# A change to a kernel

A Trainium2 kernel in raw Bass for eight cores. Each change is traced through the code before it is run; then its result is given, and at the end why.

## The inputs

From the reference program:

~~~python
kernel_name = 'mk_vit_tower_d1_tok_img256_r4_ca8fe8'
~~~

The reference program's inputs, by name, type and shape, before any split over the cores:

~~~text
x: float32 [16, 1, 224, 224]
L0_tok_W: float32 [64, 64]
L0_tok_b: float32 [64]
L0_attn_Wk: float32 [64, 64]
L0_attn_Wq: float32 [64, 64]
L0_attn_Wv: float32 [64, 64]
L0_attn_Wlr: float32 [64, 1]
L0_attn_blr: float32 [1]
L0_attn_Ws: float32 [2, 64, 64]
L0_attn_bs: float32 [2, 64]
L0_ffn_ln1_w: float32 [64]
L0_ffn_ln2_w: float32 [64]
L0_ffn_wq: float32 [64, 64]
L0_ffn_wk: float32 [32, 64]
L0_ffn_wv: float32 [32, 64]
L0_ffn_wo: float32 [64, 64]
L0_ffn_router_w: float32 [8, 64]
L0_ffn_w1: float32 [8, 170, 64]
L0_ffn_w2: float32 [8, 64, 170]
L0_ffn_w3: float32 [8, 170, 64]
~~~

## The kernel

This version passes the check below. Parts that the changes do not touch are left out, as marked.

~~~python
from contextlib import ExitStack
import numpy as np
import concourse.bass as bass
from concourse import mybir
F32 = mybir.dt.float32
F32R = mybir.dt.float32r
BF16 = mybir.dt.bfloat16
ALU = mybir.AluOpType
ACT = mybir.ActivationFunctionType
AX = mybir.AxisListType
IMAGES = 16
CORES = 8
OWN = IMAGES // CORES
SIDE = 28
TOK = SIDE * SIDE
TP = 112
NT = TOK // TP
D = 64
PATCH = 8
NH, NKV, HD = 4, 2, 16
# ... lines 21 to 28 left out
HALF = IMAGES * TOK // 2
WIDE = 512
GROUP_W = [WIDE] * (HALF // WIDE) + [HALF % WIDE]
GROUPS = len(GROUP_W)
GROUP_AT = [sum(GROUP_W[:g]) for g in range(GROUPS)]
CHUNK = 128
BANK = 512
# ... lines 36 to 44 left out
C_ID = 0
C_MEAN = C_ID + 128
C_LESS0 = C_MEAN + 128
C_HALF = C_LESS0 + D
# ... lines 49 to 53 left out
C_DEN = C_PAIR + PAIRS * 128
C_FOLD = C_DEN + 128
C_LOW64 = C_FOLD + 64
# ... lines 57 to 59 left out
C_ALL = C_RANK + NT * NE
F_TOK, F_KV, F_W1, F_W1T, F_KT, F_COLS = 0, D, 3 * D, 4 * D, 5 * D, 7 * D
F_BTOK, F_B0, F_B1, F_BLR, F_WLR = range(F_COLS, F_COLS + 5)
F_ALL = F_COLS + 5
def shape_constants():
# ... lines 65 to 67 left out
    for out in range(3):
        for r in range(128):
            part, d = (r % 64) // 16, r % 16
            src = (out * 2 + r // 64) * HD + d
            low = part % 2 if out < 2 else part // 2
            c[src, (C_SELL if low else C_SELH) + out * 128 + r] = 1
# ... lines 74 to 80 left out
    c[:, C_FOLD:C_FOLD + 64] = np.concatenate([np.eye(64), np.eye(64)])
# ... lines 82 to 89 left out
    for f in range(1, D):
        c[f, C_LESS0 + f] = 1
        c[0, C_LESS0 + f] = -1
# ... lines 93 to 99 left out
class Steps:
# ... lines 101 to 104 left out
    def link(self, ins):
        self.n += 1
        ins.then_inc(self.sem, 1)
        self.eng.wait_ge(self.sem, self.base + self.n)
def vit_block(nc, A):
    ctx = ExitStack()
    with ctx:
        def sb(name, shape, dt=F32):
            return ctx.enter_context(nc.sbuf_tensor(name, shape, dt))
        def sem(name):
            return ctx.enter_context(nc.semaphore(name))
        con = sb("con", [128, C_ALL])
# ... lines 117 to 121 left out
        ident = con[:, C_ID:C_ID + 128]
# ... lines 123 to 129 left out
        NV = NKV * HD
        NA = 2 * QK
# ... lines 132 to 139 left out
        wmh = sb("wmh", [128, 2 * PAIRS * PAIR_W], F32R)
        wml = sb("wml", [128, 2 * PAIRS * PAIR_W], F32R)
        w2 = sb("w2", [128, 3 * PAIRS, D])
        wo = sb("wo", [128, D])
        gacc = sb("gacc", [128, 2, D + 1])
# ... lines 145 to 151 stand in the diff
        x1_pair = sb("x1_pair", [TP, NT, OWN, D])
        h_of = [h_all[:, i, :, :] for i in range(OWN)]
        x1_of = [x1_pair[:, :, i, :] for i in range(OWN)]
        each = lambda name, shape, dt=F32: [sb(f"{name}_{i}", shape, dt) for i in range(OWN)]
        rows = [TP, NT, D]
# ... lines 157 to 166 left out
        def first(name, shape):
            return first_room.enter_context(nc.sbuf_tensor(name, shape, F32))
        wide = lambda name: first(name, [128, WIDE])
        fraw = first("fraw", [128, F_ALL])
        w_tok = first("w_tok", [128, 128])[:]
        w_z1, w_kw1, w_kmv, w_w1t, w_turn = [first(n, [128, D])[:] for n in ("w_z1", "w_kw1", "w_kmv", "w_w1t", "w_turn")]
        w_w1 = fraw[:, F_W1:F_W1 + D]
        halves = [slice(a, a + D) for a in (0, D)]
        fmean = first("fmean", [128, 1])
        bias_tok = first("bias_tok", [128, 1])
        half_bias = first("half_bias", [128, 3])
        x1f = first("x1f", [128, HALF])
        eps_ln = first("eps_ln", [128, 1])
        hsq, logv, rs1 = [[wide(f"{n}_{k}") for k in range(2)] for n in ("hsq", "logv", "rs1")]
        error, dz2f, dsum, dz1f = [wide(n) for n in ("error", "dz2f", "dsum", "dz1f")]
        si2, t2, si2m, u2 = [wide(n) for n in ("si2", "t2", "si2m", "u2")]
        alr_rows = first("alr_rows", [128, 2 * HALF // CHUNK])
        si1, u1 = [[wide(f"{n}_{k}") for k in range(2)] for n in ("si1", "u1")]
        t1, si1m = wide("t1"), wide("si1m")
        xs_rows = [first(f"xs_rows{k}", [128, 2 * WIDE // CHUNK, 2 * D]) for k in range(2)]
        dz_rows = first("dz_rows", [128, 2 * WIDE // CHUNK, 2 * D])
        mraw = first("mraw", [128, 2 * PAIRS * PAIR_W])
        own_mid = [first(f"own_mid{i}", rows) for i in range(OWN)]
        own_sq = [first(f"own_sq{i}", rows) for i in range(OWN)]
        first_room.close()
        h2, x2 = each("h2", rows), each("x2", rows)
# ... lines 193 to 195 left out
        sq2 = sb("sq2", rows)
# ... lines 197 to 206 left out
        xc, sg = [early_each(n, rows) for n in ("xc", "sg")]
        sq = sg
        xd = early_each("xd", [TP, NT, 2, D])
        xh, xs, qkh, qkl = [[early(f"{n}_{i}", [r, TOK], F32R) for i in range(OWN)]
                            for n, r in (("xh", 128), ("xs", 128), ("qkh", QK), ("qkl", QK))]
# ... lines 212 to 220 left out
        P = ctx.enter_context(nc.psum_tensor("P", [128, 8, BANK], F32))
        B_DZ, B_Z1, B_KMV, B_Z2, B_DA, B_XS = 0, 2, 3, 4, 5, 6
        GRAD_AT = BANK // 2
# ... lines 224 to 245 left out
        signals = {
# ... lines 247 to 249 left out
            "later_loaded": "each of LATER_LOADS has landed",
            "pool_set": "Pool: one memset done (Pool's own order)",
            "first_set": "Pool: the memsets that the first stage reads are done",
            "set_done": "Pool: the remaining memsets are done",
            "dve_steps": "DVE: one step of a chain of dependent DVE instructions done",
            "bias_ps": "PE: mean of the patch bias",
            "fold_w_ps": "PE: both layers' weights folded with the key projection",
            "less0_ps": "PE: Wk with feature 0's row taken off the others",
            "centre_ready": "DVE: centred patch weights and bias",
            "fw_ready": "DVE: the folded first-pass weights",
            "masks_ready": "DVE: selection, identity and causal mask copies",
            "high_parts": "ACT: high part of weight block n (SPLIT)",
            "weights_split": "DVE: low part of weight block n (SPLIT)",
# ... lines 263 to 289 left out
            "xs_turned": "PE: tokens (odd counts), silu of layer 1 (even counts) turned to rows",
            "xs_saved": "ACT: those rows in SBUF",
            "alr_ready": "ACT: tanh of the learning-rate logits",
            "dz_turned": "PE: a layer's gradient turned to rows",
            "dz_saved": "DVE: those rows times the learning rate",
            "grad_ps": "PE: group g added to the weight gradients",
            "gsum_ready": "DVE: gradient sums in SBUF",
            "gfold_ps": "PE: weight and bias gradients",
            "nws_ready": "DVE: updated weights and biases",
            "wz_ps": "PE: Wq times layer 1's new weights",
            "wz_pair_ready": "DVE: the same, block diagonal for two images",
            "w1_pair_ready": "DVE: layer 2's new weights, block diagonal",
            "query_ps": "PE: queries",
            "recall1_ps": "PE: layer 1's pre-activation",
            "recall_silu1": "ACT: its silu",
            "a1_ready": "DVE: layer 1's output",
            "recall2_ps": "PE: layer 2's pre-activation",
            "recall_silu2": "ACT: its silu",
            "recalled": "DVE: layer 2's output",
            "recalled_ps": "PE: the same turned to token rows",
            "qx_zero": "Pool: rows below the queries zeroed, then the normalised inputs x2",
# ... lines 311 to 313 left out
            "mxt_ps": "PE: a chunk's maxima as rows",
# ... lines 315 to 321 left out
            "den_ps": "PE: each head's sum on all its rows",
# ... lines 323 to 334 left out
            "xmh_ready": "ACT: its high part",
            "xm_ready": "DVE: high | low parts",
# ... lines 337 to 340 left out
            "wt_ps": "PE: the same turned to rows",
            "wth_ready": "ACT: their high part",
            "wts_ready": "DVE: high | low parts",
# ... lines 344 to 347 left out
            "bw_ps": "PE: a pair's routing weights on its rows",
# ... lines 349 to 352 left out
            "fold_ps": "PE: both experts of each pair summed, token rows",
# ... lines 354 to 356 left out
        S = {name: sem(name) for name in signals}
# ... lines 358 to 367 left out
        in_prepare = {
            "xd_ps": "PE: the same turned to features",
            "xh_ready": "ACT: its high part",
            "xs_ready": "DVE: high | low parts",
# ... lines 372 to 374 left out
            "qkh_ready": "ACT: its high part",
            "qkl_ready": "DVE: its low part",
            "v_high": "ACT: a key head's values, product of the high parts",
            "v_saved": "DVE: the values",
            "spread0_ps": "PE: chunk 0 of two heads' rows",
            "spread1_ps": "PE: chunk 1 of two heads' rows",
            "rows0_ready": "chunk 0 of those rows in SBUF",
            "rows1_ready": "chunk 1 of those rows in SBUF",
# ... lines 383 to 395 left out
        XT_BANK = B_DZ
        QUERY_BANK = [B_Z1, B_KMV]
        def spread_rows(eng, copy, i, o, c):
            dst, first, b = kx[i] if o == 2 else qx[i], 0 if o == 2 else 2 * o, spread_bank(i, o) + c
            eng.wait_ge(SP[i][f"spread{c}_ps"], o + 1)
            copy(dst[0:64, first, tok_cols(c)], P[0:64, b, 0:width(c)])
            copy(dst[0:64, first + 1, tok_cols(c)],
                 P[64:128, b, 0:width(c)]).then_inc(SP[i][f"rows{c}_ready"], 1)
        block = ctx.enter_context(nc.Block())
        D_AFTER, D_ROUTER = 2, 23
        SPLIT = [(araw[:, 0:NA], wah[:], wal[:], 0), (araw[:, NA:], wv[:, 0:NV], wv[:, NV:], 0),
                 (rraw[:], wr[:, 0:NB], wr[:, NB:], 1)]
# ... lines 408 to 413 stand in the diff
                       (rraw[0:64, :], A["router"]), (rraw[64:128, :], A["router"]),
                       (lnw[0:64, :], A["lnw"]), (lnw[64:128, :], A["lnw"]),
                       (mraw[0:64], A["w13"]), (mraw[64:128], A["w13"]), (w2[:], A["w2"]), (wo[:], A["wo"]))
        @block.sync
        def _(sp):
# ... lines 419 to 426 left out
            for dst, src in LATER_LOADS:
                sp.dma_start(dst, src).then_inc(S["later_loaded"], 16)
            for i in range(OWN):
                for c, (t0, t1) in enumerate(CHUNKS):
# ... lines 431 to 434 left out
        def _(pool):
# ... lines 436 to 438 left out
            settings = [(wz_pair[:], 0.0), (w1_pair[:], 0.0), (xs_rows[0][:, :, 0:1], 1.0), (xs_rows[1][:, :, 0:1], 1.0), (wt[:], 0.0)]
# ... lines 440 to 449 left out
            half = con[0:TP, C_HALF:C_HALF + NT]
            for i in range(OWN):
                pool.wait_ge(S["own_var"], i + 1)
                stats = st[i]
                nc.gpsimd.tensor_tensor(stats[:, 3, :], stats[:, 2, :], half, ALU.pow).then_inc(S["own_rstd"], 1)
            def rstd(stats, asked, given, count):
                pool.wait_ge(asked, count)
                nc.gpsimd.tensor_tensor(stats[:, 3, :], stats[:, 2, :], half, ALU.pow).then_inc(given, 1)
# ... lines 458 to 462 left out
            def prepare(i):
                if i:
# ... lines 465 to 469 left out
                    for k in range(OWN):
                        scale = st[k][:, 3, :].unsqueeze(2).broadcast_to(rows)
# ... lines 472 to 478 left out
            def scores(i):
                for n, (kb, q0, q1) in enumerate(PIECES):
# ... lines 481 to 501 left out
            def experts(j):
                for n in range(27):
                    if n % 3 == 2 and n > 2:
                        g = n // 3 - 1
                        c, p = g // PAIRS, g % PAIRS
                        w, cols = width(c), tok_cols(c)
# ... lines 508 to 514 left out
                        before = zz[:, 0, 0:w] if p == 1 else zacc[:, cols]
                        ins = nc.gpsimd.tensor_tensor(zacc[:, cols], before, zz[:, g % 2, 0:w], ALU.add)
                        ins.then_inc(S["z_added"], 2 if p == 1 else 1)
# ... lines 518 to 521 left out
        def _(pe):
            mm = nc.tensor.matmul
            def transposes(src, rows, b, ready):
                for c, (t0, t1) in enumerate(CHUNKS):
                    for t in range(t0, t1):
                        last = nc.tensor.transpose(P[0:rows, b + c, (t - t0) * TP:(t - t0 + 1) * TP],
                                                   src(t), ident[0:TP, 0:TP])
                    last.then_inc(ready, 1)
            pe.wait_ge(S["loaded"], 16 * len(FIRST_LOADS))
            pe.wait_ge(S["first_set"], 1)
            mm(P[:, 4, 0:1], con[:, C_MEAN:C_MEAN + 128], fraw[:, F_BTOK:F_BTOK + 1],
               start=True, stop=True).then_inc(S["bias_ps"], 1)
# ... lines 534 to 541 stand in the diff
                last.then_inc(ready, 1)
            def own_tokens(i):
                pe.wait_ge(S["own_in"], 32)
                if OWN_FROM + i >= 2:
                    pe.wait_ge(S["log_ready"], OWN_FROM + i - 1)
                tiled(OWN_BANK[i], lambda t: own[:, i * TOK + t * TP:i * TOK + (t + 1) * TP], tokw[:], S["own_ps"])
            def product(bank, weights, moving, g, first=True, last=True):
                return mm(P[:, bank, 0:GROUP_W[g]], weights, moving, start=first, stop=last)
# ... lines 550 to 556 left out
            def variances(g):
# ... lines 558 to 562 left out
                product(4 + g % 4, con[:, C_MEAN:C_MEAN + 128], hsq[g % 2][:, 0:GROUP_W[g]], g).then_inc(S["var_ps"], 1)
            pe.wait_ge(S["centre_ready"], 1)
            centred(0)
            for g in range(GROUPS):
                if g + 1 < GROUPS:
# ... lines 568 to 573 left out
            def same_half(bank, weights, moving, g, first, last):
                for r in halves:
                    ins = mm(P[r, bank, 0:GROUP_W[g]], weights(r), moving[r, :], start=first, stop=last)
                return ins
            def other_half(bank, weights, moving, g, first, last):
                for k, r in enumerate(halves):
                    ins = mm(P[halves[1 - k], bank, 0:GROUP_W[g]], weights[r, :], moving[r, :], start=first, stop=last)
                return ins
            def to_rows(src, g, banks, at, weights, turned_back):
                for j in range(GROUP_W[g] // CHUNK):
                    for k, r in enumerate(halves):
                        for c in halves:
                            tok = slice(j * CHUNK + c.start, j * CHUNK + c.stop)
                            last = mm(P[c, banks[k], at + j * D:at + (j + 1) * D], src[r, tok], weights(r),
# ... lines 588 to 601 stand in the diff
            pe.wait_ge(S["x1f_ready"], GROUPS - 2)
            other_half(B_Z1, w_z1, x1f[:, cols_of(0)], 0, True, True).then_inc(S["z1_ps"], 1)
            for g in range(GROUPS + 1):
                if g < GROUPS:
                    x, s1 = x1f[:, cols_of(g)], si1[g % 2][:, 0:GROUP_W[g]]
                    if g >= 1:
                        pe.wait_ge(S["curve2"], 3 * g - 1)
                    else:
                        pe.wait_ge(S["log_ready"], GROUPS)
# ... lines 611 to 613 left out
                        pe.wait_ge(S["xt_saved"], 2)
                    if g >= 2:
                        pe.wait_ge(S["dsum_ready"], g - 1)
                if g < GROUPS:
                    other_half(B_Z2, w_kw1, x, g, True, False).then_inc(S["early_ps"], 1)
# ... lines 619 to 643 stand in the diff
                if g + 1 < GROUPS:
                    pe.wait_ge(S["curve1"], 3 * g + 2)
                    other_half(B_Z1, w_z1, x1f[:, cols_of(g + 1)], g + 1, True, True).then_inc(S["z1_ps"], 1)
                if g < GROUPS:
# ... lines 648 to 666 stand in the diff
            pe.wait_ge(S["nws_ready"], 1)
            mm(P[:, 0, 0:D], wq_t[:], nws[0:D, 0, 0:D], start=True, stop=True).then_inc(S["wz_ps"], 1)
            weights_split = S["weights_split"]
            def recall():
                pe.wait_ge(S["wz_pair_ready"], 1)
                for c in range(2):
                    mm(P[:, 4 + c, 0:width(c)], wz_pair[:], xt[:, tok_cols(c)], start=True, stop=True).then_inc(S["recall1_ps"], 1)
                pe.wait_ge(S["w1_pair_ready"], 1)
                for c in range(2):
                    pe.wait_ge(S["a1_ready"], c + 1)
                    mm(P[:, 6 + c, 0:width(c)], w1_pair[:], recall_t[:, tok_cols(c)], start=True,
                       stop=True).then_inc(S["recall2_ps"], 1)
                for c, (t0, t1) in enumerate(CHUNKS):
                    pe.wait_ge(S["recalled"], c + 1)
                    for t in range(t0, t1):
                        last = nc.tensor.transpose(P[0:TP, 4 + c, (t - t0) * 128:(t - t0 + 1) * 128],
                                                   recall_t[:, t * TP:(t + 1) * TP], ident)
# ... lines 684 to 689 left out
            def prepare(i):
# ... lines 691 to 695 left out
                if not i:
                    pe.wait_ge(weights_split, len(SPLIT))
                for c in range(2):
                    pe.wait_ge(S["xs_ready"], c + 1)
                    for k in range(2):
                        for w in (wah, wal):
                            last = mm(P[0:QK, qk_bank(i, c) + k, 0:width(c)], w[:, k * QK:(k + 1) * QK],
                                      xs[i][:, tok_cols(c)], start=(w is wah), stop=(w is wal))
# ... lines 704 to 706 left out
                for t in range(NT):
                    last = mm(P[0:TP, b + 2, t * 2 * NV:(t + 1) * 2 * NV], xs[i][:, t * TP:(t + 1) * TP], wv[:],
# ... lines 709 to 711 left out
                for o in range(3):
                    for c in range(2):
# ... lines 714 to 718 left out
                        if o == 2:
                            pe.wait_ge(S[f"rows{c}_ready"], 1)
                        bank = spread_bank(i, o) + c
                        mm(P[:, bank, 0:width(c)], sel[0:QK, o, :], qkh[i][:, tok_cols(c)], start=True, stop=False)
                        mm(P[:, bank, 0:width(c)], sel[0:QK, 3 + o, :], qkl[i][:, tok_cols(c)], start=False,
                           stop=True).then_inc(S[f"spread{c}_ps"], 1)
                    yield
            def maxima(i):
# ... lines 727 to 731 left out
                for qt in range(NT):
                    for h in range(NH):
                        for k0, k1 in key_chunks(qt):
# ... lines 735 to 739 left out
                            last = mm(flat[0:TP, o + k0:o + k0 + wide], qx[i][:, h, qt * TP:(qt + 1) * TP],
                                      kx[i][:, h // 2, k0:k0 + wide], start=True, stop=diag >= k1)
                            if diag < k1:
                                last = mm(flat[0:TP, o + diag:o + k1], idb[:],
# ... lines 744 to 747 left out
            def shift(i):
                pe.wait_ge(S["max_ready"], i + 1)
                if not i:
                    for c in range(2):
                        pe.wait_ge(SP[1][f"rows{c}_ready"], 3)
                for c, (t0, t1) in enumerate(CHUNKS):
                    for t in range(t0, t1):
                        last = mm(P[64:96, SHIFT_BANK[i] + c, (t - t0) * TP:(t - t0 + 1) * TP], mx[i][:, t, :],
                                  ident[0:TP, 0:TP], start=True, stop=True)
                    last.then_inc(S["mxt_ps"], 1)
                yield
            def scores(i):
                if i:
                    pe.wait_ge(S["exp_done"], 22)
                def weights(n):
                    kb, q0, q1 = PIECES[n]
                    for hp in range(2):
# ... lines 765 to 770 left out
                        for j in range(2):
                            first_q = min(q0, q1 - LEAST)
                            last = mm(P[0:TP, (m % 2) * 2 + j, 0:q1 - first_q], kx[i][:, hp, kb * TP:(kb + 1) * TP],
                                      qx[i][:, 2 * hp + j, first_q:q1], start=True, stop=True)
                        last.then_inc(S["st_ps"], 1)
                def values(n):
# ... lines 777 to 781 left out
                    for h in range(NH):
                        last = mm(P[32 * h:32 * h + 32, 6 + c, q0 - 448 * c:q1 - 448 * c], v1[i][:, kb, h // 2, :],
# ... lines 784 to 827 left out
            def experts(j):
                def up(n):
                    c, p, k = n // 12, n // 3 % 4, n % 3
                    m = TAIL_W if k == 2 else MAIN
                    for b, ready, freed in ((2, "h1_ps", "silu_done"), (4, "h3_ps", "hh_ready")):
# ... lines 833 to 845 left out
                        for w in (wmh, wml):
                            last = mm(P[0:m, b + n % 2, 0:width(c)], w[:, o:o + m], xm[j][:, tok_cols(c)],
                                      start=(w is wmh), stop=(w is wml))
                        last.then_inc(S[ready], 1)
                def down(g):
# ... lines 851 to 857 left out
                    mm(P[:, 7, 0:w], selp[:, p, :], wts[j][:, tok_cols(c)], start=True,
# ... lines 859 to 864 left out
                    for e in range(2):
                        mm(P[64 * e:64 * e + 64, 6, 0:w], w2[:, 3 * p + e, :], hh[:, g % 2, e, 0:w], start=True,
                           stop=False)
                    for e in range(2):
                        last = mm(P[64 * e:64 * e + 64, 6, 0:w], w2[64 * e:64 * e + TAIL, 3 * p + 2, :],
# ... lines 870 to 877 left out
            def finish(j):
                for c, (t0, t1) in enumerate(CHUNKS):
# ... lines 880 to 885 left out
                    for t in range(t0, t1):
                        last = mm(fold_out(end, c, t - t0), zacc[:, t * TP:(t + 1) * TP],
                                  con[:, C_FOLD:C_FOLD + 64], start=True, stop=not end)
                    if end:
                        pe.wait_ge(S["z_ready"], 8 * OWN)
                        for t in range(t1 - t0):
                            last = mm(fold_out(end, c, t), zz[:, 1, t * TP:(t + 1) * TP],
                                      con[:, C_FOLD:C_FOLD + 64], start=False, stop=True)
# ... lines 894 to 897 left out
        def _(act):
            copy = lambda out, in_: nc.scalar.activation(out, in_, ACT.Copy)
            def evacuate(dst, rows, b, ps, ready, i, per, n, S=S):
                for c in range(2):
                    act.wait_ge(S[ps], i * per + n + c)
                    copy(dst[0:rows, tok_cols(c)], P[0:rows, b + c, 0:width(c)]).then_inc(S[ready], 1)
# ... lines 904 to 907 left out
            def curve(dst, bank, func, bias, scale, w):
                return nc.scalar.activation(dst[:, 0:w], P[:, bank, 0:w], func, bias=bias, scale=scale)
            def row_tiles(at, w):
                return P[:, B_XS:B_XS + 2, at:at + w // 2].rearrange("p h (j f) -> p h j f", f=D)
            def rows_saved(dst, first, at, w, n, skip=0):
                act.wait_ge(S["xs_turned"], n)
                m = w // CHUNK
                rows = dst[:, 0:2 * m, first + skip:first + D].rearrange("p (h j) f -> p h j f", h=2)
                copy(rows, row_tiles(at, w)[:, :, :, skip:]).then_inc(S["xs_saved"], 1)
            def squares(g):
                act.wait_ge(S["hc_ps"], g + 1)
                curve(hsq[g % 2], g % 4, ACT.Square, bias_tok[:], 1.0, GROUP_W[g]).then_inc(S["hsq_ready"], 1)
            def high_part(n):
                raw, high, low, ln = SPLIT[n]
                if n == 0:
                    act.wait_ge(S["later_loaded"], 16 * len(LATER_LOADS))
                nc.scalar.activation(high, raw, ACT.Copy, scale=lnw[:, ln:ln + 1]).then_inc(S["high_parts"], 1)
            act.wait_ge(S["centre_ready"], 1)
            b_0, b_1 = fraw[:, F_B0:F_B0 + 1], fraw[:, F_B1:F_B1 + 1]
            squares(0)
            for g in range(GROUPS):
                w = GROUP_W[g]
                if g + 1 < GROUPS:
# ... lines 931 to 934 left out
                curve(logv[g % 2], 4 + g % 4, ACT.Ln, eps_ln[:], 1.0, w).then_inc(S["log_ready"], 1)
# ... lines 936 to 940 left out
            def layer1(g):
                w, k = GROUP_W[g], g % 2
                act.wait_ge(S["z1_ps"], g + 1)
                curve(si1[k], B_Z1, ACT.Silu, b_0, 1.0, w).then_inc(S["curve1"], 1)
                if g >= 1:
                    act.wait_ge(S["slope1"], g)
                curve(t1, B_Z1, ACT.Tanh, half_bias[:, 0:1], 0.5, w).then_inc(S["curve1"], 1)
                act.wait_ge(S["curve1"], 3 * g + 1)
                nc.scalar.activation(si1m[:, 0:w], si1[k][:, 0:w], ACT.Copy, bias=-1.0).then_inc(S["curve1"], 1)
# ... lines 950 to 974 stand in the diff
                        act.wait_ge(S[given], c + 1)
                        nc.scalar.activation(silu_t[:, tok_cols(c)], P[:, bank + c, 0:width(c)], ACT.Silu,
                                             bias=nws[:, layer, D:D + 1]).then_inc(S[done], 1)
                yield
            def memory(i):
# ... lines 980 to 1009 left out
            def shift(i):
                act.wait_ge(S["mxt_ps"], 2 * i + 1)
                for h in range(NH):
                    nc.scalar.activation(qx[i][64:96, h, tok_cols(0)], P[64:96, SHIFT_BANK[i], 0:width(0)], ACT.Copy,
                                         scale=con[64:96, C_MAXROW + h:C_MAXROW + h + 1]
                                         ).then_inc(S["mrow_act"], 1)
                yield
            def scores(i):
                for n, (kb, q0, q1) in enumerate(PIECES):
# ... lines 1019 to 1036 left out
            def after(i):
                for c in range(2):
                    cols = tok_cols(c)
                    act.wait_ge(S["den_ps"], 2 * i + c + 1)
                    nc.scalar.activation(yn[:, cols], P[:, DEN_BANK[i] + c, 0:width(c)], ACT.Ln).then_inc(S["den_log"], 1)
                    act.wait_ge(S["den_log"], 2 * i + c + 1)
                    nc.scalar.activation(yn[:, cols], yn[:, cols], ACT.Exp, scale=-1.0).then_inc(S["rden_ready"], 1)
# ... lines 1044 to 1057 left out
            def experts(j):
                for n in range(26):
                    if n < 24:
# ... lines 1061 to 1065 left out
                        nc.scalar.activation(su[0:r, n % 2, 0:w], P[0:r, 2 + n % 2, 0:w],
                                             ACT.Silu).then_inc(S["silu_done"], 1)
# ... lines 1068 to 1077 left out
        def _(dve):
# ... lines 1079 to 1083 left out
            def variance(src, centre, var, link, st, sq, xc=None):
                if centre:
                    link(V.reduce_sum(st[:, 0, :], src, axis=AX.X))
                    link(V.scalar_tensor_tensor(xc, over_tiles(st[:, 0, :]), -1.0 / D, src, ALU.mult, ALU.add))
# ... lines 1088 to 1090 left out
                V.tensor_scalar(st[:, 2, :], st[:, 5, :], 1.0 / D, EPS_LN if centre else EPS_RMS, ALU.mult,
                                ALU.add).then_inc(var, 1)
            dve.wait_ge(S["loaded"], 16 * len(FIRST_LOADS))
            dve.wait_ge(S["first_set"], 1)
            link(V.reduce_sum(fmean[:], fraw[:, F_TOK:F_TOK + D], axis=AX.X))
            link(V.tensor_scalar(fmean[:], fmean[:], -1.0 / D, None, ALU.mult))
            for r in halves:
                V.tensor_scalar(w_tok[r, r], fraw[r, F_TOK:F_TOK + D], fmean[r, :], None, ALU.add)
            dve.wait_ge(S["bias_ps"], 1)
            V.tensor_tensor(bias_tok[:], fraw[:, F_BTOK:F_BTOK + 1], P[:, 4, 0:1], ALU.subtract).then_inc(S["centre_ready"], 1)
            dve.wait_ge(S["fold_w_ps"], 1)
            V.tensor_copy(w_z1, P[:, 5, 0:D])
# ... lines 1103 to 1109 stand in the diff
            V.tensor_copy(w_turn[:, 0:1], fraw[:, F_WLR:F_WLR + 1])
            V.tensor_tensor(w_kmv, fraw[:, F_KV:F_KV + D], fraw[:, F_KV + D:F_KV + 2 * D], ALU.subtract)
            V.tensor_scalar(w_w1t, fraw[:, F_W1T:F_W1T + D], -0.5, None, ALU.mult)
            V.tensor_scalar(half_bias[:], fraw[:, F_B0:F_B0 + 3], 0.5, None, ALU.mult)
            for half in range(2):
                V.tensor_copy(wk_less0[D:2 * D, half * D:(half + 1) * D], con[D:2 * D, C_ID + D:C_ID + 2 * D])
            def low_part(n):
                raw, high, low, ln = SPLIT[n]
                dve.wait_ge(S["high_parts"], n + 1)
                V.scalar_tensor_tensor(low, raw, lnw[:, ln:ln + 1], high.bitcast(F32), ALU.mult,
                                       ALU.subtract).then_inc(S["weights_split"], 1)
            for g in range(GROUPS):
# ... lines 1122 to 1126 left out
                V.scalar_tensor_tensor(x1f[:, cols_of(g)], P[:, g % 4, 0:GROUP_W[g]], bias_tok[:],
                                       rs1[g % 2][:, 0:GROUP_W[g]], ALU.add, ALU.mult).then_inc(S["x1f_ready"], 1)
# ... lines 1129 to 1131 left out
            dve.wait_ge(S["later_loaded"], 16 * len(LATER_LOADS))
            dve.wait_ge(S["set_done"], 1)
            V.tensor_copy(sel[:], con[:, C_SELH:C_SELH + 768].rearrange("p (o r) -> p o r", o=6))
            V.tensor_copy(selp[:], con[0:40, C_PAIR:C_PAIR + PAIRS * 128].rearrange("p (o r) -> p o r", o=PAIRS))
            V.tensor_copy(idb[:], con[0:TP, C_ID:C_ID + TP])
            V.tensor_copy(maskb[:], con[0:TP, C_MASK:C_MASK + TP]).then_inc(S["masks_ready"], 1)
            def before_first(g):
                w = GROUP_W[g]
                dve.wait_ge(S["da_ps"], g + 1)
                V.tensor_tensor(dsum[:, 0:w], P[:, B_DA, 0:w], error[:, 0:w], ALU.add).then_inc(S["dsum_ready"], 1)
                dve.wait_ge(S["slope1"], g + 1)
                dve.wait_ge(S["dsum_ready"], g + 1)
                V.scalar_tensor_tensor(dz1f[:, 0:w], u1[g % 2][:, 0:w], -2.0, dsum[:, 0:w], ALU.add,
                                       ALU.mult).then_inc(S["dz1_ready"], 1)
            def slope1(g):
                w, k = GROUP_W[g], g % 2
                dve.wait_ge(S["curve1"], 3 * g + 3)
                V.scalar_tensor_tensor(u1[k][:, 0:w], t1[:, 0:w], -1.0, si1m[:, 0:w], ALU.add,
                                       ALU.mult).then_inc(S["slope1"], 1)
            def add_gradient(g):
                dve.wait_ge(S["grad_ps"], g + 1)
                src = P[:, B_DZ:B_DZ + 2, GRAD_AT:GRAD_AT + 2 * D]
                if g:
                    dve.wait_ge(S["grad_added"], g)
                    ins = V.tensor_tensor(gparts[:], gparts[:], src, ALU.add)
                else:
                    ins = V.tensor_copy(gparts[:], src)
                ins.then_inc(S["grad_added"], 1)
            def weighted_rows(g, first, n):
                dve.wait_ge(S["dz_turned"], n)
                dve.wait_ge(S["alr_ready"], g + 1)
                if g >= 1:
                    dve.wait_ge(S["grad_ps"], g)
                w, t = GROUP_W[g], 2 * GROUP_AT[g] // CHUNK
                m = w // CHUNK
                src = P[:, B_DZ:B_DZ + 2, 0:w // 2].rearrange("p h (j f) -> p h j f", f=D)
# ... lines 1168 to 1185 stand in the diff
                dve.wait_ge(S["slope2"], g + 1)
                dve.wait_ge(S["kmv_used"], g + 1)
                V.scalar_tensor_tensor(dz2f[:, 0:w], u2[:, 0:w], -2.0, error[:, 0:w], ALU.add,
# ... lines 1189 to 1207 stand in the diff
            link(V.scalar_tensor_tensor(gtmp[:], gacc[:], -1.0, gacc[:], ALU.mult, ALU.max))
            link(V.tensor_scalar(gtmp[:], gtmp[:], EPS_ADAM, None, ALU.add))
            link(V.reciprocal(gtmp[:], gtmp[:]))
            link(V.scalar_tensor_tensor(gtmp[:], gacc[:], LR, gtmp[:], ALU.mult, ALU.mult))
            V.tensor_tensor(nws[:], nws[:], gtmp[:], ALU.subtract).then_inc(S["nws_ready"], 1)
            dve.wait_ge(S["wz_ps"], 1)
            for r in halves:
                last = V.tensor_copy(wz_pair[r, r], P[r, 0, 0:D])
            last.then_inc(S["wz_pair_ready"], 1)
            dve.wait_ge(S["nws_ready"], 1)
# ... lines 1218 to 1223 stand in the diff
                                stats[:, at, :].unsqueeze(2).unsqueeze(3).broadcast_to([TP, NT, 2, D]),
                                ALU.mult).then_inc(ready, 1)
            def low_parts(dst, high, low, b, given, ready, i, S=S):
                r = dst.shape[0]
                for c in range(2):
                    dve.wait_ge(S[given], 2 * i + c + 1)
                    V.scalar_tensor_tensor(dst[:, tok_cols(c)], high[:, tok_cols(c)].bitcast(F32),
                                           con[0:r, low:low + 1], P[0:r, b + c, 0:width(c)], ALU.mult,
                                           ALU.add).then_inc(S[ready], 1)
# ... lines 1233 to 1235 left out
            router = Steps(dve, S["route_steps"])
            def recall():
                for c in range(2):
                    cols = tok_cols(c)
                    dve.wait_ge(S["query_ps"], c + 1)
# ... lines 1241 to 1246 stand in the diff
                    V.tensor_tensor(recall_t[:, cols], recall_t[:, cols], silu_t[:, cols], ALU.add).then_inc(S["recalled"], 1)
                yield
            def memory(i):
                S, link, stats = SM[i], pre[i].link, st[i]
                for c, (t0, t1) in enumerate(CHUNKS):
                    dve.wait_ge(recalled_ps, c + 1)
                    answer = P[0:TP, 4 + c, 0:(t1 - t0) * 128].rearrange("p (t k f) -> p t k f", k=OWN, f=D)[:, :, i, :]
                    link(V.tensor_tensor(h2[i][:, t0:t1, :], h_of[i][:, t0:t1, :], answer, ALU.add))
                link(V.reduce_sum(stats[:, 0, :], h2[i][:], axis=AX.X))
                V.scalar_tensor_tensor(xc[i][:], over_tiles(stats[:, 0, :]), -1.0 / D, h2[i][:], ALU.mult, ALU.add).then_inc(S["xc_ready"], 1)
# ... lines 1257 to 1259 left out
                V.tensor_scalar(stats[:, 1, :], stats[:, 5, :], 1.0 / D, EPS_LN, ALU.mult, ALU.add)
                V.tensor_scalar(stats[:, 2, :], stats[:, 5, :], (1.0 + EPS_RMS) / D, EPS_RMS * EPS_LN, ALU.mult,
                                ALU.add).then_inc(S["var_pre"], 1)
# ... lines 1263 to 1266 left out
            def prepare(i):
                low_parts(xs[i], xh[i], C_LOW64, 4 * i, "xh_ready", "xs_ready", 0, SP[i])
                yield
                for c in range(2):
                    cols, b = tok_cols(c), qk_bank(i, c)
                    dve.wait_ge(SP[i]["qk_ps"], c + 1)
                    V.tensor_tensor(qk[i][:, cols], P[0:QK, b, 0:width(c)], rope[:, 0, cols], ALU.mult)
                    V.tensor_tensor(qk_sin[i][:, cols], P[0:QK, b + 1, 0:width(c)], rope[:, 1, cols],
                                    ALU.mult).then_inc(SP[i]["rope_read"], 1)
                    dve.wait_ge(SP[i]["rope_read"], c + 1)
                    V.tensor_tensor(qk[i][:, cols], qk[i][:, cols], qk_sin[i][:, cols], ALU.add).then_inc(SP[i]["rope_done"], 1)
                    yield
                for c in range(2):
                    cols = tok_cols(c)
                    dve.wait_ge(SP[i]["qkh_ready"], c + 1)
                    V.tensor_tensor(qkl[i][:, cols], qk[i][:, cols], qkh[i][:, cols].bitcast(F32),
# ... lines 1283 to 1286 left out
                for g in range(NKV):
                    last = V.tensor_tensor(v1[i][:, :, g, 0:HD], v1[i][:, :, g, 0:HD], v[:, :, 1, g, :], ALU.add)
# ... lines 1289 to 1310 left out
            def shift(i):
                dve.wait_ge(S["mxt_ps"], 2 * i + 2)
                for h in range(NH):
                    V.tensor_scalar(qx[i][64:96, h, tok_cols(1)], P[64:96, SHIFT_BANK[i] + 1, 0:width(1)],
                                    con[64:96, C_MAXROW + h:C_MAXROW + h + 1], None,
                                    ALU.mult).then_inc(S["mrow_dve"], 1)
                yield
            rank = con[0:TP, C_RANK:C_RANK + NT * NE].rearrange("p (t e) -> p t e", e=NE)
            def after(i):
# ... lines 1320 to 1328 left out
                V.tensor_tensor(x2[i][:], x2[i][:], tiles(b), ALU.add).then_inc(S["wo_used"], 1)
# ... lines 1330 to 1332 left out
                V.tensor_tensor(h2[i][:], h2[i][:], x2[i][:], ALU.add).then_inc(S["rest_ready"], 1)
# ... lines 1334 to 1338 left out
            def route(i):
# ... lines 1340 to 1346 left out
                link(V.tensor_tensor(rs(2), rs(2), lg[:, :, 1, :], ALU.add))
# ... lines 1348 to 1403 left out
            def finish(j):
                for c, (t0, t1) in enumerate(CHUNKS):
# ... lines 1406 to 1408 left out
                    V.tensor_tensor(x2[j][:, t0:t1, :], h2[j][:, t0:t1, :], folded, ALU.add).then_inc(S["out_ready"], 1)
                    yield
            second_pass(recall, memory, prepare, maxima, shift, scores, after, route, spread, experts, finish)
LOAD_FROM = [0, 1, 3, 6, 9, GROUPS]
# ... lines 1413 to 1419 left out
def load_columns(k):
    first, end = LOAD_FROM[k], LOAD_FROM[k + 1]
# ... lines 1422 to 1429 left out
def lay_out(x, L0_tok_W, L0_tok_b, L0_attn_Wk, L0_attn_Wq, L0_attn_Wv, L0_attn_Wlr, L0_attn_blr, L0_attn_Ws,
# ... lines 1431 to 1434 left out
    halves = np.concatenate([patches[:, :HALF], patches[:, HALF:]], 0)
# ... lines 1436 to 1443 left out
    half = HD // 2
# ... lines 1445 to 1462 left out
    con, rope = shape_constants()
# ... lines 1464 to 1488 left out
~~~

## The check

Each version is built for the chip and then run in the instruction-level simulator with its race detector on. The run must end, and the outputs must be finite and agree with the reference within bounds. A version can fail by a data race, a semaphore race, a deadlock, NaN or inf, wrong values, a read of memory that it has not written, or a refusal by the build. The simulator fills memory that was never written with NaN and refuses most reads of bytes that still belong to an earlier tile.

## Change 1, to the kernel above

~~~diff
--- before.py
+++ after.py
@@ -145,7 +145,7 @@
         gtmp = sb("gtmp", [128, 2, D + 1])
         gsum = sb("gsum", [128, 2 * D])
         gparts = sb("gparts", [128, 2, 2 * D])
-        wk_less0 = sb("wk_less0", [128, 2 * D])
+        wk_less0, wk_twice = [sb(n, [128, 2 * D]) for n in ("wk_less0", "wk_twice")]
         own = sb("own", [128, OWN * TOK])
         xt = sb("xt", [128, TOK])
         h_all = sb("h_all", [TP, OWN, NT, D])
@@ -408,6 +408,7 @@
         for k in range(2 * PAIRS):
             part = slice(k * PAIR_W, (k + 1) * PAIR_W)
             SPLIT.append((mraw[:, part], wmh[:, part], wml[:, part], 1))
+        SPLIT_EARLY = 3
         FIRST_LOADS = ((fraw[:], A["fw"]), (con[:, 0:C_FIRST], A["con"][:, 0:C_FIRST]), (ws[:], A["ws"]))
         LATER_LOADS = ((con[:, C_FIRST:], A["con"][:, C_FIRST:]), (rope[:], A["rope"]), (wq_t[:], A["wq_t"]), (wq_pair[:], A["wq"]),
                        (araw[0:64, :], A["attnw"]), (araw[64:128, :], A["attnw"]),
@@ -534,8 +535,9 @@
             for l in range(2):
                 last = mm(P[:, 5, l * D:(l + 1) * D], fraw[0:D, F_KT:F_KT + 2 * D], ws[0:D, l, 0:D], start=True, stop=True)
             last.then_inc(S["fold_w_ps"], 1)
-            mm(P[0:D, 6, 0:D], con[0:D, C_LESS0:C_LESS0 + D], fraw[0:D, F_KV:F_KV + D],
-               start=True, stop=True).then_inc(S["less0_ps"], 1)
+            for r in halves:
+                last = mm(P[r, 6, 0:D], con[0:D, C_LESS0:C_LESS0 + D], fraw[0:D, F_KV:F_KV + D], start=True, stop=True)
+            last.then_inc(S["less0_ps"], 1)
             def tiled(b, lhs, rhs, ready):
                 for t in range(NT):
                     last = mm(P[0:TP, b, t * D:(t + 1) * D], lhs(t), rhs, start=True, stop=True)
@@ -588,14 +590,22 @@
                                       start=True, stop=True)
                 last.then_inc(S[turned_back], 1)
             def gradient(g):
+                n = 2 * GROUP_W[g] // CHUNK
+                xs = xs_rows[g % 2]
+                def add(t, out, rows, cols, layer, first, last):
+                    for k, r in enumerate(halves):
+                        ins = mm(P[out, B_DZ + 1 - k, GRAD_AT + cols.start:GRAD_AT + cols.stop], xs[r, t, rows],
+                                 dz_rows[r, t, layer], start=first, stop=last)
+                    return ins
+                low, high = halves
+                pe.wait_ge(S["xs_saved"], 2 * g + 2)
                 pe.wait_ge(S["dz_saved"], 2 * g + 2)
-                pe.wait_ge(S["xs_saved"], 2 * g + 2)
-                n = 2 * GROUP_W[g] // CHUNK
                 for t in range(n):
-                    for c in halves:
-                        for k, r in enumerate(halves):
-                            last = mm(P[c, B_DZ + 1 - k, GRAD_AT:GRAD_AT + 2 * D], xs_rows[g % 2][r, t, c],
-                                      dz_rows[r, t, :], start=t == 0, stop=t == n - 1)
+                    add(t, low, low, high, high, t == 0, t + 1 == n)
+                    add(t, high, high, high, high, t == 0, t + 1 == n)
+                for t in range(0, n, 2):
+                    add(t, low, low, low, low, t == 0, t + 2 == n)
+                    last = add(t + 1, high, low, low, low, t == 0, t + 2 == n)
                 last.then_inc(S["grad_ps"], 1)
             own_half = lambda r: ident[r, r]
             pe.wait_ge(S["set_done"], 1)
@@ -619,25 +629,23 @@
                 if g >= 1:
                     same_half(B_DA, lambda r: w_w1t[r, :], dz2f[:, 0:GROUP_W[g - 1]], g - 1, True,
                               True).then_inc(S["da_ps"], 1)
-                    if g >= 2:
-                        pe.wait_ge(S["grad_added"], g - 1)
-                    to_rows(dz2f, g - 1, (B_DZ + 1, B_DZ), 0, own_half, "dz_turned")
                 if g < GROUPS:
-                    if g == 0:
+                    if g >= 1:
+                        pe.wait_ge(S["xs_saved"], 2 * g)
+                    else:
                         pe.wait_ge(S["x1f_ready"], GROUPS)
-                    else:
+                    to_rows(x, g, (B_XS, B_XS + 1), 0, lambda r: w_turn[r, :], "xs_turned")
+                if g < GROUPS:
+                    if g >= 1:
                         pe.wait_ge(S["kmv_used"], g)
                     pe.wait_ge(S["curve1"], 3 * g + 1)
                     other_half(B_KMV, w_kmv, x, g, True, False).then_inc(S["early_ps"], 1)
                     pe.wait_ge(S["early_ps"], 2 * g + 1)
                     same_half(B_Z2, lambda r: w_w1[r, :], s1, g, False, True).then_inc(S["z2_ps"], 1)
-                    if g >= 1:
-                        pe.wait_ge(S["xs_saved"], 2 * g)
-                    to_rows(x, g, (B_XS, B_XS + 1), 0, lambda r: w_turn[r, :], "xs_turned")
                 if g >= 1:
-                    pe.wait_ge(S["dz1_ready"], g)
-                    pe.wait_ge(S["dz_saved"], 2 * g - 1)
-                    to_rows(dz1f, g - 1, (B_DZ + 1, B_DZ), 0, own_half, "dz_turned")
+                    if g >= 2:
+                        pe.wait_ge(S["grad_added"], g - 1)
+                    to_rows(dz2f, g - 1, (B_DZ + 1, B_DZ), 0, own_half, "dz_turned")
                 if g == 0:
                     pe.wait_ge(S["own_ready"], OWN)
                     transposes(lambda t: x1_pair[:, t, :, :].rearrange("p i f -> p (i f)"), 128, XT_BANK, S["xt_ps"])
@@ -648,19 +656,22 @@
                     pe.wait_ge(S["early_ps"], 2 * g + 2)
                     same_half(B_KMV, own_half, s1, g, False, True).then_inc(S["kmv_ps"], 1)
                 if g >= 1:
-                    gradient(g - 1)
+                    pe.wait_ge(S["dz1_ready"], g)
+                    pe.wait_ge(S["dz_saved"], 2 * g - 1)
+                    to_rows(dz1f, g - 1, (B_DZ + 1, B_DZ), 0, own_half, "dz_turned")
                 if g < GROUPS:
                     pe.wait_ge(S["xs_saved"], 2 * g + 1)
                     to_rows(si1[g % 2], g, (B_XS + 1, B_XS), GRAD_AT, own_half, "xs_turned")
+                if g >= 1:
+                    gradient(g - 1)
             pe.wait_ge(S["gsum_ready"], 1)
-            mm(P[:, B_DA, 0:D], wk_less0[0:D, :], gsum[0:D, 0:D], start=True, stop=True)
+            pe.wait_ge(S["later_loaded"], 16 * len(LATER_LOADS))
+            mm(P[:, B_DA, 0:D], wk_twice[:], gsum[:, 0:D], start=True, stop=True)
             mm(P[:, B_DA + 1, 0:D], wk_less0[:], gsum[:, D:2 * D], start=True, stop=True)
-            for l in range(2):
-                for half in range(2):
-                    last = mm(P[half * D:(half + 1) * D, B_DZ, l:l + 1], gsum[0:1, l * D:(l + 1) * D], ident[0:1, 0:1],
-                              start=True, stop=True)
+            for l, row0 in enumerate((con[:, C_FOLD:C_FOLD + 1], ident[:, 0:1])):
+                for r in halves:
+                    last = mm(P[r, B_DZ, l:l + 1], gsum[:, l * D:(l + 1) * D], row0, start=True, stop=True)
             last.then_inc(S["gfold_ps"], 1)
-            pe.wait_ge(S["later_loaded"], 16 * len(LATER_LOADS))
             for c in range(2):
                 mm(P[:, QUERY_BANK[c], 0:width(c)], wq_pair[:], xt[:, tok_cols(c)], start=True,
                    stop=True).then_inc(S["query_ps"], 1)
@@ -950,25 +961,27 @@
             layer1(0)
             for g in range(GROUPS):
                 w, k = GROUP_W[g], g % 2
-                act.wait_ge(S["z2_ps"], g + 1)
-                curve(si2, B_Z2, ACT.Silu, b_1, 1.0, w).then_inc(S["curve2"], 1)
-                curve(t2, B_Z2, ACT.Tanh, half_bias[:, 1:2], 0.5, w).then_inc(S["curve2"], 1)
-                act.wait_ge(S["curve2"], 3 * g + 1)
-                nc.scalar.activation(si2m[:, 0:w], si2[:, 0:w], ACT.Copy, bias=-1.0).then_inc(S["curve2"], 1)
                 act.wait_ge(S["xs_turned"], 2 * g + 1)
                 t, m = 2 * GROUP_AT[g] // CHUNK, w // CHUNK
                 rates = alr_rows[:, t:t + 2 * m].rearrange("p (h j) -> p h j", h=2)
                 nc.scalar.activation(rates, row_tiles(0, w)[:, :, :, 0], ACT.Tanh, bias=half_bias[:, 2:3],
                                      scale=0.5).then_inc(S["alr_ready"], 1)
                 rows_saved(xs_rows[k], 0, 0, w, 2 * g + 1, skip=1)
-                if 1 <= g <= len(SPLIT):
-                    high_part(g - 1)
+                act.wait_ge(S["z2_ps"], g + 1)
+                curve(si2, B_Z2, ACT.Silu, b_1, 1.0, w).then_inc(S["curve2"], 1)
+                curve(t2, B_Z2, ACT.Tanh, half_bias[:, 1:2], 0.5, w).then_inc(S["curve2"], 1)
+                act.wait_ge(S["curve2"], 3 * g + 1)
+                nc.scalar.activation(si2m[:, 0:w], si2[:, 0:w], ACT.Copy, bias=-1.0).then_inc(S["curve2"], 1)
                 if g == 0:
                     act.wait_ge(S["xt_ps"], 1)
                     copy(xt[:, tok_cols(0)], P[:, XT_BANK, 0:width(0)]).then_inc(S["xt_saved"], 1)
                 if g + 1 < GROUPS:
                     layer1(g + 1)
                 rows_saved(xs_rows[k], D, GRAD_AT, w, 2 * g + 2)
+                if 1 <= g <= SPLIT_EARLY:
+                    high_part(g - 1)
+            for n in range(SPLIT_EARLY, len(SPLIT)):
+                high_part(n)
             def recall():
                 for layer, (bank, given, done) in enumerate(((4, "recall1_ps", "recall_silu1"), (6, "recall2_ps", "recall_silu2"))):
                     for c in range(2):
@@ -1103,7 +1116,8 @@
             V.tensor_copy(w_kw1, P[:, 5, D:2 * D])
             dve.wait_ge(S["less0_ps"], 1)
             for half in range(2):
-                last = V.tensor_copy(wk_less0[0:D, half * D:(half + 1) * D], P[0:D, 6, 0:D])
+                V.tensor_copy(wk_less0[0:D, half * D:(half + 1) * D], P[0:D, 6, 0:D])
+                last = V.tensor_copy(wk_twice[:, half * D:(half + 1) * D], P[:, 6, 0:D])
             last.then_inc(S["fw_ready"], 1)
             for n, r in enumerate(halves):
                 V.tensor_copy(w_turn[r, 1:], con[r, C_ID + n * D + 1:C_ID + (n + 1) * D])
@@ -1168,18 +1182,17 @@
                 rates = alr_rows[:, t:t + 2 * m].rearrange("p (h j) -> p h j", h=2).unsqueeze(3).broadcast_to([128, 2, m, D])
                 dst = dz_rows[:, 0:2 * m, first:first + D].rearrange("p (h j) f -> p h j f", h=2)
                 V.scalar_tensor_tensor(dst, rates, 1.0, src, ALU.add, ALU.mult).then_inc(S["dz_saved"], 1)
+            slope1(0)
             for g in range(GROUPS):
                 w, k = GROUP_W[g], g % 2
                 if g >= 1:
                     before_first(g - 1)
                     weighted_rows(g - 1, D, 2 * g - 1)
-                    slope1(g)
-                    weighted_rows(g - 1, 0, 2 * g)
-                else:
-                    slope1(g)
                 dve.wait_ge(S["kmv_ps"], g + 1)
                 dve.wait_ge(S["curve2"], 3 * g + 1)
                 V.tensor_tensor(error[:, 0:w], P[:, B_KMV, 0:w], si2[:, 0:w], ALU.add).then_inc(S["kmv_used"], 1)
+                if g >= 1:
+                    weighted_rows(g - 1, 0, 2 * g)
                 dve.wait_ge(S["curve2"], 3 * g + 3)
                 V.scalar_tensor_tensor(u2[:, 0:w], t2[:, 0:w], -1.0, si2m[:, 0:w], ALU.add,
                                        ALU.mult).then_inc(S["slope2"], 1)
@@ -1189,19 +1202,24 @@
                                        ALU.mult).then_inc(S["dz2_ready"], 1)
                 if g >= 1:
                     add_gradient(g - 1)
+                if g + 1 < GROUPS:
+                    slope1(g + 1)
                 if g == 0:
                     dve.wait_ge(S["xt_ps"], 2)
                     V.tensor_copy(xt[:, tok_cols(1)], P[:, XT_BANK + 1, 0:width(1)]).then_inc(S["xt_saved"], 1)
-                if 1 <= g <= len(SPLIT):
+                if 1 <= g <= SPLIT_EARLY:
                     low_part(g - 1)
             before_first(GROUPS - 1)
             weighted_rows(GROUPS - 1, D, 2 * GROUPS - 1)
             weighted_rows(GROUPS - 1, 0, 2 * GROUPS)
             link(V.tensor_scalar(nws[:], ws[:], 1.0 - LR * WD, None, ALU.mult))
             dve.wait_ge(S["grad_ps"], GROUPS)
+            low_part(SPLIT_EARLY)
             add_gradient(GROUPS - 1)
             dve.wait_ge(S["grad_added"], GROUPS)
             V.tensor_tensor(gsum[:], gparts[:, 0, :], gparts[:, 1, :], ALU.add).then_inc(S["gsum_ready"], 1)
+            low_part(SPLIT_EARLY + 1)
+            low_part(SPLIT_EARLY + 2)
             dve.wait_ge(S["gfold_ps"], 1)
             link(V.tensor_scalar(gacc[:, :, 0:D], P[:, B_DA:B_DA + 2, 0:D], -MAX_ALR / (2 * D), None, ALU.mult))
             link(V.tensor_scalar(gacc[:, :, D], P[:, B_DZ, 0:2], -MAX_ALR / (2 * D), None, ALU.mult))
@@ -1218,6 +1236,8 @@
             for r in halves:
                 last = V.tensor_copy(w1_pair[r, r], nws[r, 1, 0:D])
             last.then_inc(S["w1_pair_ready"], 1)
+            low_part(SPLIT_EARLY + 3)
+            low_part(SPLIT_EARLY + 4)
             rs = lambda k: rt[:, k, :, :]
             def twice(dup, src, stats, ready, at=3):
                 V.tensor_tensor(dup[:], src.unsqueeze(2).broadcast_to([TP, NT, 2, D]),
@@ -1241,6 +1261,8 @@
                     dve.wait_ge(S["recall_silu1"], c + 1)
                     V.tensor_tensor(recall_t[:, cols], silu_t[:, cols], P[:, QUERY_BANK[c], 0:width(c)],
                                     ALU.add).then_inc(S["a1_ready"], 1)
+                for n in range(SPLIT_EARLY + 5, len(SPLIT)):
+                    low_part(n)
                 for c in range(2):
                     cols = tok_cols(c)
                     dve.wait_ge(S["recall_silu2"], c + 1)
~~~

### Trace

1. Hunks in order.
   - `wk_twice` [128,128] is added beside `wk_less0`, 512 B per partition.
   - `SPLIT_EARLY = 3`.
   - The less0 matmul writes both halves of bank 6.
   - `gradient` becomes four block products in banks B_DZ and B_DZ+1.
   - The PE loop moves `to_rows(x)` ahead of KMV, `to_rows(dz2f)` behind `z2_ps`, `to_rows(dz1f)` behind `kmv_ps`, and `gradient(g-1)` last.
   - The weight fold uses `wk_twice`, all 128 rows of `gsum`, and a `C_FOLD` column; the `later_loaded` wait moves up.
   - ACT reads the turned x rows before layer 2's curves, and high parts 3 onward follow the loop.
   - DVE copies `wk_twice`, runs `slope1` one group ahead, and spreads `low_part` over later places.

2. Sizes. HALF = 6272, so there are 12 groups of 512 and one of 128; GROUPS = 13. `n // 3 % 4` and `z_ready` 8*OWN give PAIRS = 4, so len(SPLIT) = 3 + 8 = 11. ACT issues high parts 0..2 at g = 1..3, then 3..10. DVE issues low 0..2, then 3, then 4 and 5, then 6 and 7, then 8..10. That is 11 in order, and PE's `weights_split` wait for 11 is met.

3. less0. Both matmuls read con and fraw partitions 0..63 and write P[0:64] and P[64:128] of bank 6, which are different quadrants. The increment sits on the second, and the Trainium skill's TensorE page has matmuls completing in program order. DVE reads P[:,6] after `less0_ps`, and the last copy carries `fw_ready`, so bank 6 is released after all four reads. `wk_twice` is fully written: 128 rows, both column halves.

4. Gradient, full group, n = 8. Loop one: x rows by dz2 go to P[0:64], GRAD_AT+64..127; silu rows by dz2 go to P[64:128], same columns. Loop two: even t puts x by dz1 in P[0:64], columns 0..63; odd t puts x by dz1 in P[64:128]. Does the second `start` destroy loop one's sums? The PSUM page says `first_mm` clears bits, not data, over bank × quadrants. Loop one's groups are finished by then, so their data stay. Within each loop the two interleaved groups lie in different quadrants. Last group, n = 2: t = 0 has start and stop, and t+1 = 1 likewise. All four blocks are written, so `gparts` reads no old bytes.

5. Row tiles. The PSUM page warns that two row tiles may not write one bank together. In `add`, k = 0 writes B_DZ+1 and k = 1 writes B_DZ, the same mapping as `to_rows(..., (B_DZ + 1, B_DZ), ...)`. For XS, x uses k = 0 on B_XS and silu uses k = 1 on B_XS. `xs_saved 2g+1` separates them within a group and `xs_saved 2g` separates them across groups. Z2 and KMV keep their `early_ps` waits.

6. Fold arithmetic. Layer 0: `wk_twice[:]` by `gsum[:, 0:D]` gives Wk^T (even + odd), the former sum in a different order. Layer 1 still uses `wk_less0`: Wk for rows 0..63, identity for 64..127, matching x·dz2 and silu·dz2. Bias: `C_FOLD` column 0 has ones at rows 0 and 64, where feature 0 of the x rows is the constant 1. Layer 1 takes identity column 0, row 0. `later_loaded` precedes the read. Operands are F32, K = 128, M = 64 or 128. `gsum_ready` follows DVE's last read of B_DA and B_DZ, and `gradient(12)` waited `xs_saved` 26, freeing bank 6.

7. PE loop against B_DZ. At g = 5, `to_rows(dz2f,4)` waits `grad_added` 4 (groups 0..3 added). Columns 0..255 are free because `gradient(3)` waited `dz_saved` 8. `to_rows(dz1f,4)` waits `dz1_ready` 5 and `dz_saved` 9; `gradient(4)` waits `xs_saved` 10 and `dz_saved` 10; DVE reads after `grad_ps` 5. No two engines meet in that bank.

8. Deadlock at g = 0. PE turns x (`xs_turned` 1), runs KMV and z2, transposes xt, runs z1 for group 1 after `curve1` 2, runs kmv, waits `xs_saved` 1, and turns silu. ACT: layer1(0), x rows, curve2, xt copy, layer1(1), which needs `slope1` 1. DVE gave that by the leading `slope1(0)`. DVE's `slope1(1)` waits `curve1` 6, which layer1(1) gives, and then saves xt chunk 1. PE needs `xt_saved` 2 only later. No cycle.

9. Middle, g = 5. DVE: `da_ps` 5, dz1, `dz_turned` 9. PE reaches that after `xs_saved` 10, `kmv_used` 5 and `curve1` 16, all from earlier trips of ACT or DVE. DVE then waits `kmv_ps` 6; PE gives it after `curve1` 17 without needing new DVE work. `weighted_rows(4,0)` waits `dz_turned` 10, with `dz1_ready` and `dz_saved` 9 already given. `add_gradient(4)` waits `grad_ps` 5, reached after ACT's early x rows. `slope1(6)` waits `curve1` 21; layer1(6) needs `slope1` 6, given at trip 4. Last trips: slope1(12) is in g = 11, the total is 13, and PE g = 13 needs `grad_added` 12 from DVE's g = 12. It closes.

10. Buffer reuse. `xs_rows[k]`: ACT writes after `xs_turned` 2g+1, and `gradient(g-2)` is earlier in PE order. `dz_rows`: `grad_ps` wait kept. `dz2f` is rewritten after `dz_turned` 2g-1, `dz1f` after the previous even count. `u1[(g+1)%2]` was read for group g-1 before `dz_turned` 2g, whose PE side waited `dz1_ready`. `t1` is guarded by ACT's `slope1` wait. `w_turn` was written on DVE before the x1f products, and `x1f_ready` GROUPS still precedes the turn.

11. Is B_XS free for the earlier first turn? `log_ready` 13 frees banks 6 and 7 from the variances. OWN_BANK and its reader are left out. The move drops `curve1` 1 from in front of this write; this cannot be tested on the printed lines.

12. `mraw` lies in `first_room`, whose bytes are reused after `first_room.close()`, and low parts 3..10 now read it as late as recall. Can a later tile be written earlier? DVE's h2 and xc follow low parts 8..10 in `recall`, and ACT and PE work after `recalled` does too. `mraw` starts roughly 82 KB into the room, beyond h2, x2 and sq2. The places of `silu_t` and `qx`, and the Pool wait before zeroing qx rows, are left out. If Pool or the recall silus write there on an older signal, a race follows; no printed line shows one.

13. The delayed low parts wait only for ACT high parts, which need nothing from DVE after `slope1` 13, so the added waits close. `weights_split` and `high_parts` each keep one producer.

14. Weighing. Arithmetic, flags, row tiles, counts and waits all close. The riskiest new access is the late `mraw` read; on the printed side it closes because `low_part(n)` stands before `recalled` in DVE order. The left-out writers of the reused room leave a race as the main alternative. The forecast is a pass.

Verdict before the run: it passes the check (chance of passing: 75 in 100).

### Result

The version passed the check. It also gave the right result on a Trainium2 chip.

## Why change 1 passed

A near version failed with a data race:

~~~text
PsumBankConflict: PSUM bank conflict (core 0): PE WRITE(P) and the earlier DVE READ(P) both use PSUM bank 1, partitions 0-31, and nothing orders them: the earlier instruction is DVE instruction #59 and engine PE is only synchronized with DVE instructions through #57.
[cut]
~~~

From that version to this one:

~~~diff
--- before.py
+++ after.py
@@ -600,12 +600,11 @@
                 low, high = halves
                 pe.wait_ge(S["xs_saved"], 2 * g + 2)
-                pe.wait_ge(S["dz_saved"], 2 * g + 1)
+                pe.wait_ge(S["dz_saved"], 2 * g + 2)
                 for t in range(n):
                     add(t, low, low, high, high, t == 0, t + 1 == n)
                     add(t, high, high, high, high, t == 0, t + 1 == n)
-                pe.wait_ge(S["dz_saved"], 2 * g + 2)
                 for t in range(0, n, 2):
-                    add(t, low, low, low, low, False, t + 2 == n)
-                    last = add(t + 1, high, low, low, low, False, t + 2 == n)
+                    add(t, low, low, low, low, t == 0, t + 2 == n)
+                    last = add(t + 1, high, low, low, low, t == 0, t + 2 == n)
                 last.then_inc(S["grad_ps"], 1)
             own_half = lambda r: ident[r, r]
~~~

The easiest place to break is the top of `gradient(g)`. Its matmuls write columns GRAD_AT+0..127 of banks B_DZ = 0 and B_DZ+1 = 1. DVE reads the same two banks in `weighted_rows(g, 0, 2g+2)`, at columns from 0 up to 255. The columns are disjoint, but the PSUM page's rule is by bank × quadrant: PE and DVE may not both use one there unordered, whatever the address.

This version waits `pe.wait_ge(S["dz_saved"], 2 * g + 2)` before the first `add`. That count comes from DVE's second read of those banks, so every gradient write follows it. The DVE read of the result waits `grad_ps`, and PE's next turn into the banks waits `grad_added`.

The near version waited only for `2 * g + 1` before its first loop, the layer 2 products, and for `2 * g + 2` after them. `add` with k = 0 then writes P[0:64] of bank 1 while DVE's second `weighted_rows` read is open. The message shows this kind of pair: a PE write and an earlier DVE read in bank 1, partitions 0-31. It gives no source lines; the DVE read #59 is likely that `weighted_rows(g-1, 0, 2g)` read.

The near version also had `start` False in the second loop. Here `t == 0` starts each quadrant's group again; only bits are cleared, and the finished columns keep their sums.

The trace in hindsight. The forecast was right. Steps 4 and 7 decided it: the flags of both loops, and "`gradient(4)` waits `xs_saved` 10 and `dz_saved` 10", which is the wait the near version weakened.

Step 12's "low parts 3..10 now read it as late as recall" holds for the group as a whole. `SPLIT` entries 0 to 2 are `araw` and `rraw`, so 3..10 do read `mraw`; `low_part(3)` to `low_part(7)` stand before `recall`, and only 8..10 run inside it.

Step 13 is false in "which need nothing from DVE after `slope1` 13". High part 3 follows ACT's last `rows_saved`, which waits `xs_turned` 26. PE gives that count only after `dz1_ready` 12 and `dz_saved` 23, and DVE gives both in trip 12, after `slope1` 13. The conclusion stands, because both precede `low_part(3)` in DVE order.

Steps 11 and 12 rested on left-out lines: the reader of OWN_BANK, and the Pool and ACT writers of the reused room. The pass settles both doubts for the simulator's detector; the right result on the chip is one outcome, not a proof of ordering.

To carry over. When matmuls into a PSUM bank are reordered or split into stages, check that the wait for the other engine's last read of that bank stands before the first write, even when the columns are disjoint.
